# A change to a kernel

A Trainium2 kernel in raw Bass. Each change is traced through the code before it is run; then its result is given, and at the end why.

## The inputs

From the reference program:

~~~python
kernel_name = 'mk_decoder_postln_d1_seqx_r4_422b66'
~~~

The reference program's inputs, by name, type and shape:

~~~text
x: float32 [16, 128, 1024]
ctx_4096: float32 [16, 128, 1024]
L0_attn_W_in: float32 [4096, 1024]
L0_attn_conv_w: float32 [2048, 4]
L0_attn_conv_b: float32 [2048]
L0_attn_W_x: float32 [96, 2048]
L0_attn_W_dt: float32 [2048, 64]
L0_attn_b_dt: float32 [2048]
L0_attn_A_log: float32 [2048, 16]
L0_attn_D: float32 [2048]
L0_attn_W_out: float32 [1024, 2048]
L0_xattn_Wq: float32 [512, 128]
L0_xattn_Wk: float32 [512, 128]
L0_xattn_Wv: float32 [512, 128]
L0_xattn_Wo: float32 [128, 512]
L0_xattn_bo: float32 [128]
L0_xattn_g: float32 [1, 128, 1]
L0_ffn_router_w: float32 [4, 1024]
L0_ffn_A: float32 [4, 16, 1024]
L0_ffn_B: float32 [4, 1024, 16]
~~~

## The kernel

This version passes the check below. Parts that the changes do not touch are left out, as marked.

~~~python
from contextlib import ExitStack
import numpy as np
import concourse.bass as bass
from concourse import mybir
ALU = mybir.AluOpType
ACT = mybir.ActivationFunctionType
F32 = mybir.dt.float32
AX_X = mybir.AxisListType.X
LN_EXP_SET = "natural_log_exp_and_others"
SILU_SET = "silu_and_others"
P = 128
BATCH, SEQ, H = 16, 128, 1024
TOK = BATCH * SEQ
D_IN, N, R = 2048, 16, 64
DT = D_IN // P
KC = H // P
GB = 4
GT = GB * SEQ
NG = TOK // GT
QD = 4
NQ = DT // QD
TT = TOK // P
SS = R + 2 * N
HEADS, DH = 8, 64
HID = HEADS * DH
OT = HID // P
NT = H // P
NE, ER = 4, 16
RA = NE + NE * ER
SLOTS = NT + 3
KEY_SLOTS = (3, 5, 7, 9)
HALF = 512
LN_EPS, RMS_EPS = 1e-5, 1e-6
GATE_STEPS = 12
X_MM, CONV, SS_ADD = 8, 8, 4
T_DONE, SCAN, ACCD, R_ADD, FIN1, FIN, Z_MM, BM = 13, 2, 2, 2, 2, 5, 2, 13
ONE = 1
SEMS = """const_loaded xt_loaded0 xt_loaded1 xt_loaded2 xt_loaded3 pool_const rows_set bdt_loaded a_exp a_neg x_mm conv_base conv_tap conv_done u_done
# ... lines 39 to 42 left out
ln_ok x1_stored
p2_const ph_mm ph_ok gs_ok cn_loaded ct_loaded x1_loaded xres_loaded out_stored
k_mm k_max k_neg k_exp et_mm et_ok g_mm g_ok rk1 rk2 mt_mm mt_ok
q_mm q_max q_sub q_exp q_sum q_rec q_norm qt_mm qs_ok out_mm ob_ok sq_ok
ssq_mm ssq_max ssq_pow dg_ok bc_mm y2a y2_ok l2_stats l2_aggr l2_eps l2_rstd x2_ok x2t_mm x2t_ok
ra_mm gate_step lg_neg gate_exp mg_ok mgt_mm mgt_ok delta_mm x3_add x3_ok""".split()
def program(nc, a, out):
    u_d = nc.dram_tensor("u_scratch", (DT, P, TOK), F32, kind="Internal").ap()
    b_d = nc.dram_tensor("b_scratch", (N, TOK), F32, kind="Internal").ap()
    x1_d = nc.dram_tensor("x1_scratch", (NG + 1, GB, P, H), F32, kind="Internal").ap()
    with ExitStack() as ctx:
        def sb(name, shape):
            return ctx.enter_context(nc.sbuf_tensor(name, shape, F32))
        S = {name: ctx.enter_context(nc.semaphore(name)) for name in SEMS}
        arena = sb("arena", [P, 43008])
        def at(off, *dims):
            v = arena[:, off:off + int(np.prod(dims))]
            if len(dims) == 1:
                return v
            names = "abcd"[:len(dims)]
            return v.rearrange("p (%s) -> p %s" % (" ".join(names), " ".join(names)),
                               **dict(zip(names[1:], dims[1:])))
# ... lines 65 to 90 left out
        mt = at(12800, OT, P)
        qe = at(13312, NT, HID)
        qs = at(17408, OT, H)
        ob = at(21504, H)
        sq = at(22528, H)
        dg = at(23552, NT, P)
        x2 = at(24576, H)
        x2T = at(25600, KC, P)
        mg = at(26624, P)
        mgT = at(26752, P)
        x3 = at(26880, H)
# ... lines 102 to 106 left out
        rat = at(32000, KC, RA)
        bful = at(32544, H)
# ... lines 109 to 116 left out
        ident = sb("ident", [P, P])
        ones = sb("ones", [P, P])
        mhalf = sb("mhalf", [P, 3 * TT])
# ... lines 120 to 123 left out
        bov = sb("bov", [P, 2])
        gs = sb("gs", [P, 1])
# ... lines 126 to 129 left out
        qm = sb("qm", [P, 2, HEADS])
        qz = sb("qz", [P, 2, HEADS])
        qr = sb("qr", [P, 2, HEADS])
        rn = sb("rn", [P, NT])
        lg = sb("lg", [P, NE])
        nlm = sb("nlm", [P, 1])
        lex = sb("lex", [P, NE])
# ... lines 137 to 143 left out
        banks = [ctx.enter_context(nc.psum_tensor(f"banks{i}", [P, 2 * HALF], F32)) for i in range(4)]
        def bank(i):
            return banks[i // 2][:, (i % 2) * HALF:(i % 2 + 1) * HALF]
        def following(g, q):
            return (g, q + 1) if q < NQ - 1 else (g + 1, 0)
        def by_seq(ap):
            return ap.rearrange("p (b t) -> p b t", b=GB)
# ... lines 151 to 155 left out
        def sync_tile(sp, mp, par):
            m = 2 * mp + par
            sp.wait_ge(S["x_mm"], 4 * m - 4 + X_MM)
            sp.wait_ge(S["conv_done"], 4 * m - 4 + CONV)
            sp.dma_start(wxc[par], a["WinX"][bass.ds(m, 1)].rearrange("a p k -> (a p) k"))\
                .then_inc(S[f"wx_loaded{par}"], 16)
        def sync_store_u(sp, mp, par):
            m = 2 * mp + par
            sp.wait_ge(S["u_done"], 4 * m + 4)
            sp.dma_start(u_d[bass.ds(m, 1)].rearrange("a p t -> (a p) t"), ust[par])\
                .then_inc(S[f"u_stored{par}"], 16)
# ... lines 167 to 174 left out
            def gate_weights(i):
                sp.wait_ge(S["z_mm"], 4 * s + i - 1 + Z_MM)
                sp.dma_start(wz[i % 2], a["WinZ"][QD * q + i]).then_inc(S[f"wz_loaded{i % 2}"], 16)
# ... lines 178 to 196 left out
        def sync_store(sp, b):
            sp.wait_ge(S["x3_ok"], b + 1)
            sp.dma_start(out[bass.ds(b, 1)].rearrange("a p h -> (a p) h"), x3)\
                .then_inc(S["out_stored"], 16)
        def sync_context(sp, b):
            sp.wait_ge(S["k_mm"], 4 * b)
            sp.dma_start(cn, a["ctx"][bass.ds(b, 1)].rearrange("a p n -> (a p) n"))\
                .then_inc(S["cn_loaded"], 16)
# ... lines 205 to 217 left out
        def pe_dt(pe, g, q, i):
            d = QD * q + i
            nc.tensor.matmul(bank(4 + i % 2), wdt[:, d * P:(d + 1) * P], tsb[:, bass.ds(g * GT, GT)],
                             start=True, stop=True).then_inc(S["dt_mm"], 1)
# ... lines 222 to 233 left out
        def pe_step(pe, g, q, last=False):
# ... lines 235 to 237 left out
            for n in range(N):
                U = N * s + n
# ... lines 240 to 288 left out
        def pe_keys(pe, b, o):
            if o == 0:
                pe.wait_ge(S["cn_loaded"], 16 * b + 16)
            else:
                pe.wait_ge(S["k_exp"], 4 * b + o)
            for h in range(2):
                last = nc.tensor.matmul(bank(2 + h), wk[:, o * P:(o + 1) * P],
                                        cn[:, h * HALF:(h + 1) * HALF], start=True, stop=True)
            last.then_inc(S["k_mm"], 1)
        def pe_keys_turn(pe, b, t):
            if t == 0:
                pe.wait_ge(S["k_exp"], 4 * b + 4)
                pe.wait_ge(S["qs_ok"], 8 * b)
            elif t == 1:
                pe.wait_ge(S["mt_ok"], b)
            else:
                pe.wait_ge(S["et_ok"], 8 * b + t - 1)
            dst = bank(4 + 2 * (t % 2))
            for o in range(OT):
                last = nc.tensor.transpose(dst[:, o * P:(o + 1) * P], ek[:, o, t * P:(t + 1) * P],
                                           ident[:, :])
            last.then_inc(S["et_mm"], 1)
        def pe_context(pe, b, ts):
            if ts[0] == 0:
                pe.wait_ge(S["ct_loaded"], 16 * b + 16)
                pe.wait_ge(S["et_ok"], 8 * b + 8)
            for t in ts:
                last = nc.tensor.matmul(bank(6), cT[:, t, :], ekT[:, t, :], start=(t == 0),
                                        stop=(t == NT - 1))
            if ts[-1] == NT - 1:
                last.then_inc(S["g_mm"], 1)
        def pe_values(pe, b):
            pe.wait_ge(S["g_ok"], b + 1)
            for h in range(HEADS):
                rows = slice(DH * (h % 2), DH * (h % 2 + 1))
                last = nc.tensor.matmul(bank(6)[rows, (h // 2) * P:(h // 2 + 1) * P],
                                        gT[:, h * DH:(h + 1) * DH], ph[:, h, :], start=True, stop=True)
            last.then_inc(S["mt_mm"], 1)
        def pe_query(pe, b, t):
            if t == 0:
                pe.wait_ge(S["x1_loaded"], 16 * b + 16)
            pe.wait_ge(S["q_sub"], 8 * b + max(t - 1, 0))
            nc.tensor.matmul(bank(t % 2), x1[:, t * P:(t + 1) * P], wq, start=True, stop=True)\
                .then_inc(S["q_mm"], 1)
        def pe_query_turn(pe, b, r):
            pe.wait_ge(S["q_norm"], 8 * b + r + 1)
            if r == 0:
                pe.wait_ge(S["et_ok"], 8 * b + 7)
            else:
                pe.wait_ge(S["qs_ok"], 8 * b + r)
            for o in range(OT):
                last = nc.tensor.transpose(bank(4)[:, o * P:(o + 1) * P], qe[:, r, o * P:(o + 1) * P],
                                           ident[:, :])
            last.then_inc(S["qt_mm"], 1)
        def pe_sequence(pe, b, keys, tail):
            for t in range(SLOTS):
                if t < NT:
                    pe_query(pe, b, t)
                if t < 4:
                    pe_keys_turn(pe, b, 2 * t)
                    pe_keys_turn(pe, b, 2 * t + 1)
                if tail and t in PE_TAIL:
                    PE_TAIL[t](pe, b - 1)
                if keys and t in KEY_SLOTS:
                    pe_keys(pe, b + 1, KEY_SLOTS.index(t))
                if 4 <= t < 8:
                    pe_context(pe, b, (2 * t - 8, 2 * t - 7))
                if t >= 3:
# ... lines 357 to 359 left out
        def pe_attend(pe, b, h):
            if h == 0:
                pe.wait_ge(S["mt_ok"], b + 1)
                pe.wait_ge(S["qs_ok"], 8 * b + 8)
                pe.wait_ge(S["x3_add"], 2 * b + ONE)
            else:
                pe.wait_ge(S["sq_ok"], 2 * b + 1)
            for o in range(OT):
                last = nc.tensor.matmul(bank(5), mt[:, o, :], qs[:, o, h * HALF:(h + 1) * HALF],
                                        start=(o == 0), stop=(o == OT - 1))
            last.then_inc(S["out_mm"], 1)
        def pe_squares(pe, b):
            pe.wait_ge(S["sq_ok"], 2 * b + 2)
            pe.wait_ge(S["mgt_ok"], b + ONE)
            for t in range(NT):
                last = nc.tensor.matmul(bank(7)[:, t:t + 1], sq[:, t * P:(t + 1) * P], ones[:, 0:1],
                                        start=True, stop=True)
            last.then_inc(S["ssq_mm"], 1)
        def pe_norm(pe, b, h):
            if h == 0:
                pe.wait_ge(S["dg_ok"], b + 1 + ONE)
                pe.wait_ge(S["sq_ok"], 2 * b + 2)
            else:
                pe.wait_ge(S["y2a"], 2 * b + 1)
            nc.tensor.matmul(bank(5), ones[:, :], dg[:, 4 * h:4 * h + 4, :].rearrange("p a c -> p (a c)"),
                             start=True, stop=True).then_inc(S["bc_mm"], 1)
        def pe_x2_turn(pe, b, h):
            if h == 0:
                pe.wait_ge(S["x2_ok"], b + 1)
                pe.wait_ge(S["y2a"], 2 * b + 2)
            else:
                pe.wait_ge(S["x2t_ok"], 2 * b + 1)
            for k in range(4):
                last = nc.tensor.transpose(bank(5)[:, k * P:(k + 1) * P],
                                           x2[:, h * HALF + k * P:h * HALF + (k + 1) * P], ident[:, :])
            last.then_inc(S["x2t_mm"], 1)
        def pe_router(pe, b):
            pe.wait_ge(S["x2t_ok"], 2 * b + 2)
            for k in range(KC):
                last = nc.tensor.matmul(bank(7)[:, P:P + RA], x2T[:, k, :], rat[:, k, :], start=(k == 0),
                                        stop=(k == KC - 1))
            last.then_inc(S["ra_mm"], 1)
        def pe_gated(pe, b):
            pe.wait_ge(S["mg_ok"], b + 1)
            nc.tensor.transpose(bank(7)[:, 2 * P:3 * P], mg, ident[:, :]).then_inc(S["mgt_mm"], 1)
        def pe_experts(pe, b, h):
            if h == 0:
                pe.wait_ge(S["mgt_ok"], b + 1 + ONE)
                pe.wait_ge(S["x2t_ok"], 2 * b + 2)
            else:
                pe.wait_ge(S["x3_add"], 2 * b + 1 + ONE)
            nc.tensor.matmul(bank(5), mgT, bful[:, h * HALF:(h + 1) * HALF], start=True, stop=True)\
                .then_inc(S["delta_mm"], 1)
        PE_TAIL = {
            0: lambda pe, b: pe_attend(pe, b, 0),
            1: lambda pe, b: (pe_attend(pe, b, 1), pe_squares(pe, b)),
            2: lambda pe, b: pe_norm(pe, b, 0),
            3: lambda pe, b: pe_norm(pe, b, 1),
            5: lambda pe, b: pe_x2_turn(pe, b, 0),
            6: lambda pe, b: pe_x2_turn(pe, b, 1),
            7: pe_router,
            8: pe_gated,
            9: lambda pe, b: pe_experts(pe, b, 0),
            10: lambda pe, b: pe_experts(pe, b, 1),
        }
        def act_softplus(act, g, q, tiles):
            s = NQ * g + q
            if tiles[0] == 0:
                act.wait_ge(S["dtu_ok"], s + ONE)
            for i in tiles:
                d = dt[q % 2][:, i, :]
                act.wait_ge(S["dt_mm"], 4 * s + i + 1)
                nc.scalar.activation(d, bank(4 + i % 2), ACT.Abs).then_inc(S["dt_abs"], 1)
                act.wait_ge(S["dt_abs"], 4 * s + i + 1)
                nc.scalar.activation(d, d, ACT.Exp, scale=-1.0).then_inc(S["dt_exp"], 1)
                act.wait_ge(S["dt_exp"], 4 * s + i + 1)
                nc.scalar.activation(d, d, ACT.Ln, bias=1.0).then_inc(S["dt_ln"], 1)
        def act_step(act, g, q, last=False):
            s = NQ * g + q
# ... lines 439 to 459 left out
        def act_keys(act, b, o):
            act.wait_ge(S["k_neg"], 4 * b + o + 1)
            if o == 0:
                act.wait_ge(S["et_mm"], 8 * b)
                act.wait_ge(S["rk1"], b)
            nc.scalar.activation(ek[:, o, :], banks[1][:, :], ACT.Exp, bias=nkm[:, o:o + 1],
                                 accum_out=ksum[:, o:o + 1]).then_inc(S["k_exp"], 1)
        def act_sequence(act, b, keys, tail):
            for t in range(SLOTS):
# ... lines 469 to 482 left out
                if t >= 3:
                    r = t - 3
                    act.wait_ge(S["qt_mm"], 8 * b + r + 1)
                    if r == 0:
                        act.wait_ge(S["out_mm"], 2 * b)
                    nc.scalar.activation(qs[:, :, r * P:(r + 1) * P],
                                         bank(4).rearrange("p (o n) -> p o n", o=OT), ACT.Copy)\
                        .then_inc(S["qs_ok"], 1)
                if t == 7:
                    act.wait_ge(S["g_mm"], b + 1)
                    act.wait_ge(S["mt_mm"], b)
                    nc.scalar.activation(gT, bank(6), ACT.Copy).then_inc(S["g_ok"], 1)
        def act_attended(act, b, h):
            half = slice(h * HALF, (h + 1) * HALF)
            act.wait_ge(S["out_mm"], 2 * b + h + 1)
            if h == 0:
                act.wait_ge(S["y2_ok"], b)
                act.wait_ge(S["ssq_mm"], b)
            nc.scalar.activation(ob[:, half], bank(5), ACT.Identity, bias=bov[:, 0:1])\
                .then_inc(S["ob_ok"], 1)
            nc.scalar.activation(sq[:, half], bank(5), ACT.Square, bias=bov[:, 0:1]).then_inc(S["sq_ok"], 1)
        def act_x2_turned(act, b, h):
            act.wait_ge(S["x2t_mm"], 2 * b + h + 1)
            if h == 0:
                act.wait_ge(S["ra_mm"], b)
            nc.scalar.activation(x2T[:, 4 * h:4 * h + 4, :], bank(5).rearrange("p (k t) -> p k t", k=4),
                                 ACT.Copy).then_inc(S["x2t_ok"], 1)
        def act_gate(act, b):
            act.wait_ge(S["lg_neg"], b + 1)
            nc.scalar.activation(lex[:, :], lg[:, :], ACT.Exp, bias=nlm[:, :]).then_inc(S["gate_exp"], 1)
        def act_gated_turned(act, b):
            act.wait_ge(S["mgt_mm"], b + 1)
            nc.scalar.activation(mgT, bank(7)[:, 2 * P:3 * P], ACT.Copy).then_inc(S["mgt_ok"], 1)
        ACT_TAIL = {
            0: lambda act, b: act_attended(act, b, 0),
            1: lambda act, b: act_attended(act, b, 1),
            5: lambda act, b: act_x2_turned(act, b, 0),
            6: lambda act, b: act_x2_turned(act, b, 1),
            7: act_gate,
            8: act_gated_turned,
        }
        def pool_rstd(pool, g):
            pool.wait_ge(S["ln_eps"], g + 1)
            nc.gpsimd.tensor_tensor(ve1[:, :], ve1[:, :], mhalf[:, 0:GB], ALU.pow).then_inc(S["ln_rstd"], 1)
        def pool_sequence(pool, b, tail):
            for t in range(NT):
                if tail and t == 2:
                    pool_norm(pool, b - 1)
                pool.wait_ge(S["q_rec"], 8 * b + t + 1)
                v = qe[:, t, :].rearrange("p (h d) -> p h d", h=HEADS)
                nc.gpsimd.tensor_tensor(v, v, qr[:, t % 2, :][:, :, None].broadcast_to([P, HEADS, DH]),
                                        ALU.mult).then_inc(S["q_norm"], 1)
                if tail and t == 3:
                    pool_rstd2(pool, b - 1, 0)
            if tail:
                pool_rstd2(pool, b - 1, 1)
        def pool_norm(pool, b):
            pool.wait_ge(S["ssq_max"], b + 1)
            nc.gpsimd.tensor_tensor(rn[:, :], rn[:, :], mhalf[:, 0:NT], ALU.pow).then_inc(S["ssq_pow"], 1)
            pool.wait_ge(S["ssq_pow"], b + 1)
            pool.wait_ge(S["bc_mm"], 2 * b + ONE)
            nc.gpsimd.tensor_tensor(dg, ident[:, :][:, None, :].broadcast_to([P, NT, P]),
                                    rn[:, :][:, :, None].broadcast_to([P, NT, P]), ALU.mult)\
                .then_inc(S["dg_ok"], 1)
        def pool_rstd2(pool, b, k):
            pool.wait_ge(S["l2_eps"], 2 * b + k + 1)
            nc.gpsimd.tensor_tensor(ve1[:, 0:1], ve1[:, 0:1], mhalf[:, 0:1], ALU.pow)\
                .then_inc(S["l2_rstd"], 1)
        def dve_dt(dve, g, q, tiles):
            s = NQ * g + q
            for i in tiles:
                d = dt[q % 2][:, i, :]
                dve.wait_ge(S["dt_ln"], 4 * s + i + 1)
                nc.vector.scalar_tensor_tensor(d, bank(4 + i % 2), 0.0, d, ALU.max, ALU.add)\
                    .then_inc(S["dt_ok"], 1)
        def dve_scan(dve, g, q, n, i):
            U = N * (NQ * g + q) + n
            if i == 0:
                dve.wait_ge(S["bm_ok"], U + 1 + BM)
            dve.wait_ge(S["exp_ok"], 4 * U + i + 1)
            h = hb[n % 4][:, i * GT:(i + 1) * GT]
            nc.vector.tensor_tensor_scan(h, bank(i % 2), h, 0.0, ALU.mult, ALU.add)\
                .then_inc(S["scan_ok"], 1)
# ... lines 566 to 580 left out
        def dve_out(dve, s, c):
            v = rbuf[:, c // 2, (c % 2) * HALF:(c % 2 + 1) * HALF]
            dve.wait_ge(S["o_mm"], 8 * s + c + 1 + ONE)
            dve.wait_ge(S["r_added"], 8 * s + R_ADD)
            nc.vector.tensor_tensor(v, bank(6 + c % 2), v, ALU.add).then_inc(S["r_added"], 1)
# ... lines 586 to 599 left out
        def dve_ln_apply(dve, g):
            dve.wait_ge(S["ln_rstd"], g + 1)
            for t in range(GB):
                nc.vector.tensor_scalar(rbuf[:, t, :], rbuf[:, t, :], mv1[:, t, 0:1], ve1[:, t:t + 1],
                                        ALU.subtract, ALU.mult).then_inc(S["ln_ok"], 1)
        def dve_group(dve, g, last):
            dve.wait_ge(S["acc_ok"], 64 * 4 * g + ACCD)
            nc.vector.tensor_copy(cg[:, :, :], cbt[:, bass.ds(GB * g, GB), :]).then_inc(S["cg_ok"], 1)
            for q in range(NQ):
                dve_step(dve, g, q, last and q == NQ - 1)
# ... lines 610 to 633 left out
            def skip(i):
                dve.wait_ge(S["yt_mm"], 4 * s + i + 1 + ONE)
                nc.vector.scalar_tensor_tensor(yq[:, i, :], uq[q % 2][:, i, :],
                                               dsk[:, QD * q + i:QD * q + i + 1], bank(4 + i % 2),
                                               ALU.mult, ALU.add).then_inc(S["fin1"], 1)
# ... lines 639 to 645 left out
        def dve_keys(dve, b, o):
            dve.wait_ge(S["k_mm"], 4 * b + o + 1)
            nc.vector.tensor_reduce(km[:, o:o + 1], banks[1][:, :], AX_X, ALU.max).then_inc(S["k_max"], 1)
            dve.wait_ge(S["k_max"], 4 * b + o + 1)
            if o == 0:
                dve.wait_ge(S["k_exp"], 4 * b)
            nc.vector.tensor_scalar(nkm[:, o:o + 1], km[:, o:o + 1], -1.0, None, ALU.mult)\
                .then_inc(S["k_neg"], 1)
        def dve_keys_scale(dve, b):
            dve.wait_ge(S["k_exp"], 4 * b + 4)
            nc.vector.reciprocal(rk[:, :], ksum[:, :]).then_inc(S["rk1"], 1)
            dve.wait_ge(S["rk1"], b + 1)
            nc.vector.tensor_scalar(rk[:, :], rk[:, :], DH ** -0.5, None, ALU.mult).then_inc(S["rk2"], 1)
# ... lines 659 to 665 left out
        def dve_sequence(dve, b, keys, tail):
            def start(t):
                ps = bank(t % 2).rearrange("p (h d) -> p h d", h=HEADS)
                dve.wait_ge(S["q_mm"], 8 * b + t + 1)
                nc.vector.tensor_reduce(qm[:, t % 2, :], ps, AX_X, ALU.max).then_inc(S["q_max"], 1)
                dve.wait_ge(S["q_max"], 8 * b + t + 1)
                if tail:
                    dve.wait_ge(S["qt_mm"], 8 * b - 7 + t)
                nc.vector.tensor_tensor(qe[:, t, :].rearrange("p (h d) -> p h d", h=HEADS), ps,
                                        qm[:, t % 2, :][:, :, None].broadcast_to([P, HEADS, DH]),
                                        ALU.subtract).then_inc(S["q_sub"], 1)
            def denominator(t):
                dve.wait_ge(S["q_exp"], 8 * b + t + 1)
                nc.vector.tensor_reduce(qz[:, t % 2, :], qe[:, t, :].rearrange("p (h d) -> p h d", h=HEADS),
                                        AX_X, ALU.add).then_inc(S["q_sum"], 1)
                dve.wait_ge(S["q_sum"], 8 * b + t + 1)
                if t >= 2:
                    dve.wait_ge(S["q_norm"], 8 * b + t - 1)
                nc.vector.reciprocal(qr[:, t % 2, :], qz[:, t % 2, :]).then_inc(S["q_rec"], 1)
            for t in range(SLOTS):
                if t < NT:
                    start(t)
                if 1 <= t <= NT:
                    denominator(t - 1)
                if t == 8:
                    dve_values(dve, b)
                if tail and t in DVE_TAIL:
                    DVE_TAIL[t](dve, b - 1)
                if t == 2:
                    dve_keys_scale(dve, b)
                if keys and t in KEY_SLOTS:
                    dve_keys(dve, b + 1, KEY_SLOTS.index(t))
        def dve_squares(dve, b):
            dve.wait_ge(S["ssq_mm"], b + 1)
            dve.wait_ge(S["dg_ok"], b + ONE)
            nc.vector.tensor_scalar(rn[:, :], bank(7)[:, 0:NT], 1e-24, None, ALU.max)\
                .then_inc(S["ssq_max"], 1)
        def dve_norm_stats(dve, b, k, src):
            for h in range(2):
                nc.vector.bn_stats(st1[:, 0, h, :], src[:, h * HALF:(h + 1) * HALF])\
                    .then_inc(S["l2_stats"], 1)
            dve.wait_ge(S["l2_stats"], 4 * b + 2 * k + 2)
            nc.vector.memset(idle[:, :], 0.0)
            nc.vector.bn_aggr(mv1[:, 0, :], st1[:, 0, :, :].rearrange("p a s -> p (a s)"))\
                .then_inc(S["l2_aggr"], 1)
            dve.wait_ge(S["l2_aggr"], 2 * b + k + 1)
            nc.vector.tensor_scalar(ve1[:, 0:1], mv1[:, 0, 1:2], LN_EPS, None, ALU.add)\
                .then_inc(S["l2_eps"], 1)
        def dve_norm_apply(dve, b, k, src, dst, done):
            dve.wait_ge(S["l2_rstd"], 2 * b + k + 1)
            nc.vector.tensor_scalar(dst, src, mv1[:, 0, 0:1], ve1[:, 0:1], ALU.subtract, ALU.mult)\
                .then_inc(S[done], 1)
        def dve_scaled(dve, b, h):
            half = slice(h * HALF, (h + 1) * HALF)
            dve.wait_ge(S["bc_mm"], 2 * b + h + 1 + ONE)
            dve.wait_ge(S["ob_ok"], 2 * b + 2)
            dve.wait_ge(S["gs_ok"], 1)
            nc.vector.scalar_tensor_tensor(ob[:, half], ob[:, half], gs[:, 0:1], bank(5), ALU.mult,
                                           ALU.mult).then_inc(S["y2a"], 1)
        def dve_second_sum(dve, b):
            dve.wait_ge(S["y2a"], 2 * b + 2)
            dve.wait_ge(S["xres_loaded"], 16 * b + 16)
            dve.wait_ge(S["x3_add"], 2 * b + ONE)
            nc.vector.tensor_tensor(x2, ob, xres, ALU.add).then_inc(S["y2_ok"], 1)
            dve.wait_ge(S["y2_ok"], b + 1)
            dve_norm_stats(dve, b, 0, x2)
        def dve_second_norm(dve, b):
            dve_norm_apply(dve, b, 0, x2, x2, "x2_ok")
        def dve_gates(dve, b):
            step = [0]
            def small(ins):
                step[0] += 1
                ins.then_inc(S["gate_step"], 1)
                dve.wait_ge(S["gate_step"], GATE_STEPS * b + step[0])
            ra = bank(7)[:, P:P + RA]
            of_j = lg[:, :][:, None, :].broadcast_to([P, NE, NE])
            of_e = lg[:, :][:, :, None].broadcast_to([P, NE, NE])
            dve.wait_ge(S["ra_mm"], b + 1)
            small(nc.vector.tensor_copy(lg[:, :], ra[:, 0:NE]))
            small(nc.vector.tensor_reduce(nlm[:, :], lg[:, :], AX_X, ALU.max))
            nc.vector.tensor_scalar(nlm[:, :], nlm[:, :], -1.0, None, ALU.mult).then_inc(S["lg_neg"], 1)
            small(nc.vector.tensor_tensor(cgt[:, :, :], of_j, of_e, ALU.is_gt))
            small(nc.vector.tensor_tensor(cge[:, :, :], of_j, of_e, ALU.is_ge))
# ... lines 749 to 759 left out
                                    gate[:, :][:, :, None].broadcast_to([P, NE, ER]), ALU.mult)\
                .then_inc(S["mg_ok"], 1)
            assert step[0] == GATE_STEPS
        def dve_third_sum(dve, b, h):
            half = slice(h * HALF, (h + 1) * HALF)
            dve.wait_ge(S["delta_mm"], 2 * b + h + 1)
            if h == 0:
                dve.wait_ge(S["out_stored"], 16 * b + ONE)
            nc.vector.tensor_tensor(x3[:, half], bank(5), x2[:, half], ALU.add).then_inc(S["x3_add"], 1)
            if h == 1:
                dve.wait_ge(S["x3_add"], 2 * b + 2 + ONE)
                dve_norm_stats(dve, b, 1, x3)
                dve_norm_apply(dve, b, 1, x3, x3, "x3_ok")
        DVE_TAIL = {
            2: dve_squares,
            3: lambda dve, b: dve_scaled(dve, b, 0),
            4: lambda dve, b: (dve_scaled(dve, b, 1), dve_second_sum(dve, b)),
            5: dve_second_norm,
            7: dve_gates,
            9: lambda dve, b: dve_third_sum(dve, b, 0),
            10: lambda dve, b: dve_third_sum(dve, b, 1),
        }
        block = ctx.enter_context(nc.Block())
        @block.sync
        def _(sp):
            for name in ("out_stored", "u_stored0", "u_stored1"):
                sp.sem_inc(S[name], ONE)
            for i in range(NG):
                sp.dma_start(xT[:, :, i * GT:(i + 1) * GT], a["xT"][:, :, i * GT:(i + 1) * GT])\
                    .then_inc(S[f"xt_loaded{i}"], 16)
                if i == 0:
                    sync_tile(sp, 0, 0)
                    for dst, name in consts0:
                        sp.dma_start(dst, a[name]).then_inc(S["const_loaded"], 16)
            sync_tile(sp, 0, 1)
            sp.wait_ge(S["rows_set"], 1)
            sp.dma_start(wdt[96:97, :], a["b_dt"]).then_inc(S["bdt_loaded"], 16)
            with nc.sync.Fori(1, DT // 2) as mp:
                for par in range(2):
                    sync_tile(sp, mp, par)
                    sync_store_u(sp, mp - 1, par)
            for par in range(2):
                sync_store_u(sp, DT // 2 - 1, par)
            sp.wait_ge(S["bt_rows"], TT // 4)
            sp.dma_start(b_d[:, :], tsb[R:R + N, :]).then_inc(S["b_stored"], 16)
            sp.wait_ge(S["b_stored"], 16)
            sp.wait_ge(S["u_stored0"], 8 * 16 + ONE)
            sp.wait_ge(S["u_stored1"], 8 * 16 + ONE)
            sp.wait_ge(S["phase0_c"], 1)
            sp.wait_ge(S["bt_mm"], TT // 4)
            with nc.sync.Fori(0, NG) as g:
                for q in range(NQ):
                    sync_step(sp, g, q)
            sp.wait_ge(S["o_mm"], 8 * NG * NQ + ONE)
            sp.dma_start(wo, a["WoutT"][NQ - 1]).then_inc(S["wo_loaded"], 16)
            sp.wait_ge(S["ln_ok"], GB * (NG + 1))
            sp.dma_start(x1_d[NG].rearrange("b p h -> p b h"), rbuf[:, :, :]).then_inc(S["x1_stored"], 16)
            sp.wait_ge(S["x1_stored"], 16 * (NG + 1))
            sp.wait_ge(S["o_mm"], 8 * (NG * NQ + 1) + ONE)
            for dst, name in consts2:
                sp.dma_start(dst, a[name]).then_inc(S["p2_const"], 16)
            sync_context(sp, 0)
            for b in range(2):
                sync_seq(sp, b)
            with nc.sync.Fori(2, BATCH - 1) as b:
                sync_seq(sp, b, store=b - 2)
            sync_seq(sp, BATCH - 1, store=BATCH - 3, context=False)
            sync_store(sp, BATCH - 2)
            sync_store(sp, BATCH - 1)
            sp.wait_ge(S["out_stored"], 16 * BATCH + ONE)
        @block.tensor
        def _(pe):
            pe.sem_inc(S["x_mm"], X_MM)
            for name in ("ss_mm", "o_mm", "yt_mm", "bc_mm"):
                pe.sem_inc(S[name], ONE)
            pe.sem_inc(S["t_done"], T_DONE)
            pe.sem_inc(S["z_mm"], Z_MM)
            def through_wx(mp, par):
                m = 2 * mp + par
                for j in range(4):
                    pe.wait_ge(S["u_done"], 4 * m + j + 1)
                    pe.wait_ge(S["ss_added"], 4 * m + j + 1)
                    for i in range(4):
                        t = 4 * j + i
                        last = nc.tensor.matmul(bank(4 + j)[:, i * SS:(i + 1) * SS],
                                                ust[par][:, t * P:(t + 1) * P],
                                                wxT[:, bass.ds(m, 1), :].rearrange("p a s -> p (a s)"),
                                                start=True, stop=True)
                    last.then_inc(S["ss_mm"], 1)
            pe.wait_ge(S["const_loaded"], C0)
            with nc.tensor.Fori(0, DT // 2) as mp:
# ... lines 851 to 903 left out
                PE_TAIL[t](pe, BATCH - 1)
        @block.scalar
        def _(act):
            for name in ("mgt_ok",):
                act.sem_inc(S[name], ONE)
            act.wait_ge(S["const_loaded"], C0)
            act.preload_act_table_set(LN_EXP_SET)
            nc.scalar.activation(a_sb[:, :, :], a_sb[:, :, :], ACT.Exp).then_inc(S["a_exp"], 1)
            act.preload_act_table_set(SILU_SET)
            with nc.scalar.Fori(0, DT // 2) as mp:
                for x in range(8):
                    par, tg = divmod(x, 4)
                    m = 2 * mp + par
                    count = 8 * mp + x + 1
                    act.wait_ge(S["x_mm"], count + X_MM)
                    nc.scalar.activation(cv[x % 2], bank(tg), ACT.Identity, bias=wxc[par][:, H + 4:H + 5],
                                         scale=wxc[par][:, H + 3:H + 4])\
                        .then_inc(S["conv_base"], 1)
                    if tg == 0:
                        act.wait_ge(S[f"u_stored{par}"], 16 * mp + ONE)
                        act.wait_ge(S["ss_mm"], 8 * mp + ONE)
                    act.wait_ge(S["conv_done"], count + CONV)
                    nc.scalar.activation(ust[par][:, tg * GT:(tg + 1) * GT], cv[x % 2], ACT.Silu)\
                        .then_inc(S["u_done"], 1)
            act.preload_act_table_set(LN_EXP_SET)
            act.wait_ge(S["da_zero"], 1)
            act.wait_ge(S["a_neg"], 1)
            act_softplus(act, 0, 0, range(QD))
            with nc.scalar.Fori(0, NG - 1) as g:
                for q in range(NQ):
                    act_step(act, g, q)
            for q in range(NQ):
                act_step(act, NG - 1, q, last=(q == NQ - 1))
            act.wait_ge(S["p2_const"], C2)
            for o in range(OT):
                act_keys(act, 0, o)
            act_sequence(act, 0, keys=True, tail=False)
            with nc.scalar.Fori(1, BATCH - 1) as b:
                act_sequence(act, b, keys=True, tail=True)
            act_sequence(act, BATCH - 1, keys=False, tail=True)
            for t in sorted(ACT_TAIL):
                ACT_TAIL[t](act, BATCH - 1)
        @block.gpsimd
        def _(pool):
            pool.sem_inc(S["bm_ok"], BM)
            for name in ("dtu_ok", "dg_ok"):
                pool.sem_inc(S[name], ONE)
            nc.gpsimd.memset(ident[:, :], 0.0)
            nc.gpsimd.memset(ones[:, :], 1.0)
            nc.gpsimd.memset(mhalf[:, :], -0.5)
            nc.gpsimd.memset(rbuf[:, :, :], 0.0)
            nc.gpsimd.memset(upper[:, :, :], 0.0)
            nc.gpsimd.memset(lower[:, :, :], 0.0).then_inc(S["phase0_zero"], 1)
            pool.wait_ge(S["phase0_zero"], 1)
            for e in range(NE):
                if e < NE - 1:
                    nc.gpsimd.memset(upper[:, e, e + 1:NE], 1.0)
                if e > 0:
                    nc.gpsimd.memset(lower[:, e, 0:e], 1.0)
            nc.gpsimd.affine_select(out=ident[:, :], in_=ident[:, :], compare_op=ALU.not_equal, fill=1.0,
                                    base=0, pattern=[[-1, P]], channel_multiplier=1)\
                .then_inc(S["pool_const"], 1)
            pool.wait_ge(S["ss_mean"], 2)
            flat3 = ss3[:, :, :].rearrange("p a t -> p (a t)")
            nc.gpsimd.tensor_tensor(flat3, flat3, mhalf[:, :], ALU.pow).then_inc(S["ss_rstd"], 1)
            nc.gpsimd.memset(yq, 0.0).then_inc(S["phase0_zero"], 1)
            with nc.gpsimd.Fori(0, NG) as g:
                for q in range(NQ):
                    s = NQ * g + q
                    pool.wait_ge(S["dt_ok"], 4 * s + 4)
                    pool.wait_ge(S[f"u_loaded{q % 2}"], 16 * (2 * g + q // 2 + 1))
                    pool.wait_ge(S["bm_ok"], N * s + BM)
                    nc.gpsimd.tensor_tensor(dtu, dt[q % 2], uq[q % 2], ALU.mult).then_inc(S["dtu_ok"], 1)
                    pool.wait_ge(S["dtu_ok"], s + 1 + ONE)
                    for n in range(N):
                        if q == 0 and n % 4 == 0:
                            pool.wait_ge(S[f"brep_loaded{n // 4}"], 16 * g + 16)
                        pool.wait_ge(S["t_done"], 4 * (N * s + n) - 12 + T_DONE)
                        nc.gpsimd.tensor_tensor(
                            hb[n % 4].rearrange("p (i t) -> p i t", i=QD), dtu,
                            brep[:, n:n + 1, :].broadcast_to([P, QD, GT]), ALU.mult)\
                            .then_inc(S["bm_ok"], 1)
                        if q == 1 and n == 4:
                            pool_rstd(pool, g)
            pool_rstd(pool, NG)
            pool.wait_ge(S["o_mm"], 8 * (NG * NQ + 1) + ONE)
            pool_sequence(pool, 0, tail=False)
            with nc.gpsimd.Fori(1, BATCH) as b:
                pool_sequence(pool, b, tail=True)
            pool_norm(pool, BATCH - 1)
            pool_rstd2(pool, BATCH - 1, 0)
            pool_rstd2(pool, BATCH - 1, 1)
        @block.vector
        def _(dve):
# ... lines 998 to 1078 left out
            dve.wait_ge(S["p2_const"], C2)
            nc.vector.memset(bful[NE * ER:P, :], 0.0).then_inc(S["rows_set"], 1)
            nc.vector.memset(mg[:, NE * ER:P], 0.0).then_inc(S["rows_set"], 1)
            dve.wait_ge(S["ph_mm"], 1)
            nc.vector.tensor_copy(ph, banks[0][:, :].rearrange("p (h c) -> p h c", h=HEADS))\
                .then_inc(S["ph_ok"], 1)
            nc.vector.tensor_scalar(gs[:, :], bov[:, 1:2], float(np.sqrt(SEQ)), None, ALU.mult)\
                .then_inc(S["gs_ok"], 1)
            for o in range(OT):
                dve_keys(dve, 0, o)
            dve_sequence(dve, 0, keys=True, tail=False)
            with nc.vector.Fori(1, BATCH - 1) as b:
# ... lines 1091 to 1129 left out
def kernel(**inputs):
# ... lines 1131 to 1134 left out
    aps = {k[3:]: nc.dram_tensor(k, v.shape, mybir.dt.from_np(v.dtype), kind="ExternalInput").ap()
           for k, v in arrays.items()}
    out = nc.dram_tensor("out", (BATCH, SEQ, H), F32, kind="ExternalOutput").ap()
# ... lines 1138 to 1141 left out
~~~

## The check

Each version is built for the chip and then run in the instruction-level simulator with its race detector on. The run must end, and the outputs must be finite and agree with the reference within bounds. A version can fail by a data race, a semaphore race, a deadlock, NaN or inf, wrong values, a read of memory that it has not written, or a refusal by the build. The simulator fills memory that was never written with NaN and refuses most reads of bytes that still belong to an earlier tile.

## Change 1, to the kernel above

~~~diff
--- before.py
+++ after.py
@@ -43,8 +43,8 @@
 ln_ok x1_stored
 p2_const ph_mm ph_ok gs_ok cn_loaded ct_loaded x1_loaded xres_loaded out_stored
 k_mm k_max k_neg k_exp et_mm et_ok g_mm g_ok rk1 rk2 mt_mm mt_ok
-q_mm q_max q_sub q_exp q_sum q_rec q_norm qt_mm qs_ok out_mm ob_ok sq_ok
-ssq_mm ssq_max ssq_pow dg_ok bc_mm y2a y2_ok l2_stats l2_aggr l2_eps l2_rstd x2_ok x2t_mm x2t_ok
+q_mm q_max q_sub q_exp q_sum q_rec q_norm qt_mm qs_ok out_mm sq_ok
+ssq_mm ssq_ln rnorm_ok y2a y2_ok l2_stats l2_aggr l2_eps l2_rstd x2_ok x2t_mm x2t_ok
 ra_mm gate_step lg_neg gate_exp mg_ok mgt_mm mgt_ok delta_mm x3_add x3_ok""".split()
 def program(nc, a, out):
     u_d = nc.dram_tensor("u_scratch", (DT, P, TOK), F32, kind="Internal").ap()
@@ -93,7 +93,7 @@
         qs = at(17408, OT, H)
         ob = at(21504, H)
         sq = at(22528, H)
-        dg = at(23552, NT, P)
+        rnorm = at(23552, H)
         x2 = at(24576, H)
         x2T = at(25600, KC, P)
         mg = at(26624, P)
@@ -130,7 +130,7 @@
         qm = sb("qm", [P, 2, HEADS])
         qz = sb("qz", [P, 2, HEADS])
         qr = sb("qr", [P, 2, HEADS])
-        rn = sb("rn", [P, NT])
+        gb = sb("gb", [P, 1])
         lg = sb("lg", [P, NE])
         nlm = sb("nlm", [P, 1])
         lex = sb("lex", [P, NE])
@@ -344,13 +344,13 @@
             for t in range(SLOTS):
                 if t < NT:
                     pe_query(pe, b, t)
+                if keys and t in KEY_SLOTS:
+                    pe_keys(pe, b + 1, KEY_SLOTS.index(t))
                 if t < 4:
                     pe_keys_turn(pe, b, 2 * t)
                     pe_keys_turn(pe, b, 2 * t + 1)
                 if tail and t in PE_TAIL:
                     PE_TAIL[t](pe, b - 1)
-                if keys and t in KEY_SLOTS:
-                    pe_keys(pe, b + 1, KEY_SLOTS.index(t))
                 if 4 <= t < 8:
                     pe_context(pe, b, (2 * t - 8, 2 * t - 7))
                 if t >= 3:
@@ -361,66 +361,45 @@
             if h == 0:
                 pe.wait_ge(S["mt_ok"], b + 1)
                 pe.wait_ge(S["qs_ok"], 8 * b + 8)
-                pe.wait_ge(S["x3_add"], 2 * b + ONE)
-            else:
-                pe.wait_ge(S["sq_ok"], 2 * b + 1)
+            pe.wait_ge(S["x3_add"], 2 * b + h + ONE)
             for o in range(OT):
-                last = nc.tensor.matmul(bank(5), mt[:, o, :], qs[:, o, h * HALF:(h + 1) * HALF],
+                last = nc.tensor.matmul(bank(5 + 2 * h), mt[:, o, :], qs[:, o, h * HALF:(h + 1) * HALF],
                                         start=(o == 0), stop=(o == OT - 1))
             last.then_inc(S["out_mm"], 1)
-        def pe_squares(pe, b):
-            pe.wait_ge(S["sq_ok"], 2 * b + 2)
-            pe.wait_ge(S["mgt_ok"], b + ONE)
-            for t in range(NT):
-                last = nc.tensor.matmul(bank(7)[:, t:t + 1], sq[:, t * P:(t + 1) * P], ones[:, 0:1],
-                                        start=True, stop=True)
-            last.then_inc(S["ssq_mm"], 1)
-        def pe_norm(pe, b, h):
-            if h == 0:
-                pe.wait_ge(S["dg_ok"], b + 1 + ONE)
-                pe.wait_ge(S["sq_ok"], 2 * b + 2)
-            else:
-                pe.wait_ge(S["y2a"], 2 * b + 1)
-            nc.tensor.matmul(bank(5), ones[:, :], dg[:, 4 * h:4 * h + 4, :].rearrange("p a c -> p (a c)"),
-                             start=True, stop=True).then_inc(S["bc_mm"], 1)
-        def pe_x2_turn(pe, b, h):
-            if h == 0:
-                pe.wait_ge(S["x2_ok"], b + 1)
-                pe.wait_ge(S["y2a"], 2 * b + 2)
-            else:
-                pe.wait_ge(S["x2t_ok"], 2 * b + 1)
-            for k in range(4):
-                last = nc.tensor.transpose(bank(5)[:, k * P:(k + 1) * P],
-                                           x2[:, h * HALF + k * P:h * HALF + (k + 1) * P], ident[:, :])
-            last.then_inc(S["x2t_mm"], 1)
+        def pe_squares(pe, b, h):
+            pe.wait_ge(S["sq_ok"], 2 * b + h + 1)
+            nc.tensor.matmul(bank(5 + 2 * h), ones[:, :], sq[:, h * HALF:(h + 1) * HALF],
+                             start=True, stop=True).then_inc(S["ssq_mm"], 1)
+        def pe_x2_turn(pe, b):
+            pe.wait_ge(S["x2_ok"], b + 1)
+            pe.wait_ge(S["ssq_ln"], 2 * b + 2)
+            for k in range(KC):
+                last = nc.tensor.transpose(bank(5 + 2 * (k // 4))[:, k % 4 * P:(k % 4 + 1) * P],
+                                           x2[:, k * P:(k + 1) * P], ident[:, :])
+                if k % 4 == 3:
+                    last.then_inc(S["x2t_mm"], 1)
         def pe_router(pe, b):
             pe.wait_ge(S["x2t_ok"], 2 * b + 2)
             for k in range(KC):
-                last = nc.tensor.matmul(bank(7)[:, P:P + RA], x2T[:, k, :], rat[:, k, :], start=(k == 0),
+                last = nc.tensor.matmul(bank(5)[:, 0:RA], x2T[:, k, :], rat[:, k, :], start=(k == 0),
                                         stop=(k == KC - 1))
             last.then_inc(S["ra_mm"], 1)
         def pe_gated(pe, b):
             pe.wait_ge(S["mg_ok"], b + 1)
-            nc.tensor.transpose(bank(7)[:, 2 * P:3 * P], mg, ident[:, :]).then_inc(S["mgt_mm"], 1)
-        def pe_experts(pe, b, h):
-            if h == 0:
-                pe.wait_ge(S["mgt_ok"], b + 1 + ONE)
-                pe.wait_ge(S["x2t_ok"], 2 * b + 2)
-            else:
-                pe.wait_ge(S["x3_add"], 2 * b + 1 + ONE)
-            nc.tensor.matmul(bank(5), mgT, bful[:, h * HALF:(h + 1) * HALF], start=True, stop=True)\
-                .then_inc(S["delta_mm"], 1)
+            nc.tensor.transpose(bank(7)[:, 0:P], mg, ident[:, :]).then_inc(S["mgt_mm"], 1)
+        def pe_experts(pe, b):
+            pe.wait_ge(S["mgt_ok"], b + 1)
+            for h in range(2):
+                nc.tensor.matmul(bank(5 + 2 * h), mgT, bful[:, h * HALF:(h + 1) * HALF], start=True,
+                                 stop=True).then_inc(S["delta_mm"], 1)
         PE_TAIL = {
             0: lambda pe, b: pe_attend(pe, b, 0),
-            1: lambda pe, b: (pe_attend(pe, b, 1), pe_squares(pe, b)),
-            2: lambda pe, b: pe_norm(pe, b, 0),
-            3: lambda pe, b: pe_norm(pe, b, 1),
-            5: lambda pe, b: pe_x2_turn(pe, b, 0),
-            6: lambda pe, b: pe_x2_turn(pe, b, 1),
-            7: pe_router,
-            8: pe_gated,
-            9: lambda pe, b: pe_experts(pe, b, 0),
-            10: lambda pe, b: pe_experts(pe, b, 1),
+            1: lambda pe, b: pe_attend(pe, b, 1),
+            2: lambda pe, b: (pe_squares(pe, b, 0), pe_squares(pe, b, 1)),
+            5: pe_x2_turn,
+            6: pe_router,
+            7: pe_gated,
+            8: pe_experts,
         }
         def act_softplus(act, g, q, tiles):
             s = NQ * g + q
@@ -496,38 +475,47 @@
             half = slice(h * HALF, (h + 1) * HALF)
             act.wait_ge(S["out_mm"], 2 * b + h + 1)
             if h == 0:
+                act.wait_ge(S["gs_ok"], 2)
                 act.wait_ge(S["y2_ok"], b)
-                act.wait_ge(S["ssq_mm"], b)
-            nc.scalar.activation(ob[:, half], bank(5), ACT.Identity, bias=bov[:, 0:1])\
-                .then_inc(S["ob_ok"], 1)
-            nc.scalar.activation(sq[:, half], bank(5), ACT.Square, bias=bov[:, 0:1]).then_inc(S["sq_ok"], 1)
-        def act_x2_turned(act, b, h):
-            act.wait_ge(S["x2t_mm"], 2 * b + h + 1)
-            if h == 0:
-                act.wait_ge(S["ra_mm"], b)
-            nc.scalar.activation(x2T[:, 4 * h:4 * h + 4, :], bank(5).rearrange("p (k t) -> p k t", k=4),
-                                 ACT.Copy).then_inc(S["x2t_ok"], 1)
+                act.wait_ge(S["ssq_mm"], 2 * b)
+            nc.scalar.activation(sq[:, half], bank(5 + 2 * h), ACT.Square, bias=bov[:, 0:1])
+            nc.scalar.activation(ob[:, half], bank(5 + 2 * h), ACT.Identity, bias=gb[:, 0:1],
+                                 scale=gs[:, 0:1]).then_inc(S["sq_ok"], 1)
+        def act_norm(act, b):
+            act.wait_ge(S["y2a"], b)
+            for h in range(2):
+                act.wait_ge(S["ssq_mm"], 2 * b + h + 1)
+                nc.scalar.activation(rnorm[:, h * HALF:(h + 1) * HALF], bank(5 + 2 * h), ACT.Ln)\
+                    .then_inc(S["ssq_ln"], 1)
+            act.wait_ge(S["ssq_ln"], 2 * b + 2)
+            nc.scalar.activation(rnorm, rnorm, ACT.Exp, scale=-0.5).then_inc(S["rnorm_ok"], 1)
+        def act_x2_turned(act, b):
+            for h in range(2):
+                act.wait_ge(S["x2t_mm"], 2 * b + h + 1)
+                if h == 0:
+                    act.wait_ge(S["ra_mm"], b)
+                nc.scalar.activation(x2T[:, 4 * h:4 * h + 4, :],
+                                     bank(5 + 2 * h).rearrange("p (k t) -> p k t", k=4), ACT.Copy)\
+                    .then_inc(S["x2t_ok"], 1)
         def act_gate(act, b):
             act.wait_ge(S["lg_neg"], b + 1)
             nc.scalar.activation(lex[:, :], lg[:, :], ACT.Exp, bias=nlm[:, :]).then_inc(S["gate_exp"], 1)
         def act_gated_turned(act, b):
             act.wait_ge(S["mgt_mm"], b + 1)
-            nc.scalar.activation(mgT, bank(7)[:, 2 * P:3 * P], ACT.Copy).then_inc(S["mgt_ok"], 1)
+            nc.scalar.activation(mgT, bank(7)[:, 0:P], ACT.Copy).then_inc(S["mgt_ok"], 1)
         ACT_TAIL = {
             0: lambda act, b: act_attended(act, b, 0),
             1: lambda act, b: act_attended(act, b, 1),
-            5: lambda act, b: act_x2_turned(act, b, 0),
-            6: lambda act, b: act_x2_turned(act, b, 1),
-            7: act_gate,
-            8: act_gated_turned,
+            2: act_norm,
+            5: act_x2_turned,
+            6: act_gate,
+            7: act_gated_turned,
         }
         def pool_rstd(pool, g):
             pool.wait_ge(S["ln_eps"], g + 1)
             nc.gpsimd.tensor_tensor(ve1[:, :], ve1[:, :], mhalf[:, 0:GB], ALU.pow).then_inc(S["ln_rstd"], 1)
         def pool_sequence(pool, b, tail):
             for t in range(NT):
-                if tail and t == 2:
-                    pool_norm(pool, b - 1)
                 pool.wait_ge(S["q_rec"], 8 * b + t + 1)
                 v = qe[:, t, :].rearrange("p (h d) -> p h d", h=HEADS)
                 nc.gpsimd.tensor_tensor(v, v, qr[:, t % 2, :][:, :, None].broadcast_to([P, HEADS, DH]),
@@ -536,14 +524,6 @@
                     pool_rstd2(pool, b - 1, 0)
             if tail:
                 pool_rstd2(pool, b - 1, 1)
-        def pool_norm(pool, b):
-            pool.wait_ge(S["ssq_max"], b + 1)
-            nc.gpsimd.tensor_tensor(rn[:, :], rn[:, :], mhalf[:, 0:NT], ALU.pow).then_inc(S["ssq_pow"], 1)
-            pool.wait_ge(S["ssq_pow"], b + 1)
-            pool.wait_ge(S["bc_mm"], 2 * b + ONE)
-            nc.gpsimd.tensor_tensor(dg, ident[:, :][:, None, :].broadcast_to([P, NT, P]),
-                                    rn[:, :][:, :, None].broadcast_to([P, NT, P]), ALU.mult)\
-                .then_inc(S["dg_ok"], 1)
         def pool_rstd2(pool, b, k):
             pool.wait_ge(S["l2_eps"], 2 * b + k + 1)
             nc.gpsimd.tensor_tensor(ve1[:, 0:1], ve1[:, 0:1], mhalf[:, 0:1], ALU.pow)\
@@ -695,11 +675,6 @@
                     dve_keys_scale(dve, b)
                 if keys and t in KEY_SLOTS:
                     dve_keys(dve, b + 1, KEY_SLOTS.index(t))
-        def dve_squares(dve, b):
-            dve.wait_ge(S["ssq_mm"], b + 1)
-            dve.wait_ge(S["dg_ok"], b + ONE)
-            nc.vector.tensor_scalar(rn[:, :], bank(7)[:, 0:NT], 1e-24, None, ALU.max)\
-                .then_inc(S["ssq_max"], 1)
         def dve_norm_stats(dve, b, k, src):
             for h in range(2):
                 nc.vector.bn_stats(st1[:, 0, h, :], src[:, h * HALF:(h + 1) * HALF])\
@@ -715,15 +690,11 @@
             dve.wait_ge(S["l2_rstd"], 2 * b + k + 1)
             nc.vector.tensor_scalar(dst, src, mv1[:, 0, 0:1], ve1[:, 0:1], ALU.subtract, ALU.mult)\
                 .then_inc(S[done], 1)
-        def dve_scaled(dve, b, h):
-            half = slice(h * HALF, (h + 1) * HALF)
-            dve.wait_ge(S["bc_mm"], 2 * b + h + 1 + ONE)
-            dve.wait_ge(S["ob_ok"], 2 * b + 2)
-            dve.wait_ge(S["gs_ok"], 1)
-            nc.vector.scalar_tensor_tensor(ob[:, half], ob[:, half], gs[:, 0:1], bank(5), ALU.mult,
-                                           ALU.mult).then_inc(S["y2a"], 1)
         def dve_second_sum(dve, b):
-            dve.wait_ge(S["y2a"], 2 * b + 2)
+            dve.wait_ge(S["rnorm_ok"], b + 1)
+            dve.wait_ge(S["sq_ok"], 2 * b + 2)
+            nc.vector.scalar_tensor_tensor(ob, rnorm, 1e12, ob, ALU.min, ALU.mult).then_inc(S["y2a"], 1)
+            dve.wait_ge(S["y2a"], b + 1)
             dve.wait_ge(S["xres_loaded"], 16 * b + 16)
             dve.wait_ge(S["x3_add"], 2 * b + ONE)
             nc.vector.tensor_tensor(x2, ob, xres, ALU.add).then_inc(S["y2_ok"], 1)
@@ -737,7 +708,7 @@
                 step[0] += 1
                 ins.then_inc(S["gate_step"], 1)
                 dve.wait_ge(S["gate_step"], GATE_STEPS * b + step[0])
-            ra = bank(7)[:, P:P + RA]
+            ra = bank(5)[:, 0:RA]
             of_j = lg[:, :][:, None, :].broadcast_to([P, NE, NE])
             of_e = lg[:, :][:, :, None].broadcast_to([P, NE, NE])
             dve.wait_ge(S["ra_mm"], b + 1)
@@ -760,24 +731,23 @@
                                     gate[:, :][:, :, None].broadcast_to([P, NE, ER]), ALU.mult)\
                 .then_inc(S["mg_ok"], 1)
             assert step[0] == GATE_STEPS
-        def dve_third_sum(dve, b, h):
-            half = slice(h * HALF, (h + 1) * HALF)
-            dve.wait_ge(S["delta_mm"], 2 * b + h + 1)
-            if h == 0:
-                dve.wait_ge(S["out_stored"], 16 * b + ONE)
-            nc.vector.tensor_tensor(x3[:, half], bank(5), x2[:, half], ALU.add).then_inc(S["x3_add"], 1)
-            if h == 1:
-                dve.wait_ge(S["x3_add"], 2 * b + 2 + ONE)
-                dve_norm_stats(dve, b, 1, x3)
-                dve_norm_apply(dve, b, 1, x3, x3, "x3_ok")
+        def dve_third_sum(dve, b):
+            dve.wait_ge(S["out_stored"], 16 * b + ONE)
+            for h in range(2):
+                half = slice(h * HALF, (h + 1) * HALF)
+                dve.wait_ge(S["delta_mm"], 2 * b + h + 1)
+                nc.vector.tensor_tensor(x3[:, half], bank(5 + 2 * h), x2[:, half], ALU.add)\
+                    .then_inc(S["x3_add"], 1)
+        def dve_third_stats(dve, b):
+            dve.wait_ge(S["x3_add"], 2 * b + 2 + ONE)
+            dve_norm_stats(dve, b, 1, x3)
         DVE_TAIL = {
-            2: dve_squares,
-            3: lambda dve, b: dve_scaled(dve, b, 0),
-            4: lambda dve, b: (dve_scaled(dve, b, 1), dve_second_sum(dve, b)),
-            5: dve_second_norm,
-            7: dve_gates,
-            9: lambda dve, b: dve_third_sum(dve, b, 0),
-            10: lambda dve, b: dve_third_sum(dve, b, 1),
+            3: dve_second_sum,
+            4: dve_second_norm,
+            6: dve_gates,
+            8: dve_third_sum,
+            9: dve_third_stats,
+            10: lambda dve, b: dve_norm_apply(dve, b, 1, x3, x3, "x3_ok"),
         }
         block = ctx.enter_context(nc.Block())
         @block.sync
@@ -830,7 +800,7 @@
         @block.tensor
         def _(pe):
             pe.sem_inc(S["x_mm"], X_MM)
-            for name in ("ss_mm", "o_mm", "yt_mm", "bc_mm"):
+            for name in ("ss_mm", "o_mm", "yt_mm"):
                 pe.sem_inc(S[name], ONE)
             pe.sem_inc(S["t_done"], T_DONE)
             pe.sem_inc(S["z_mm"], Z_MM)
@@ -904,8 +874,6 @@
                 PE_TAIL[t](pe, BATCH - 1)
         @block.scalar
         def _(act):
-            for name in ("mgt_ok",):
-                act.sem_inc(S[name], ONE)
             act.wait_ge(S["const_loaded"], C0)
             act.preload_act_table_set(LN_EXP_SET)
             nc.scalar.activation(a_sb[:, :, :], a_sb[:, :, :], ACT.Exp).then_inc(S["a_exp"], 1)
@@ -946,7 +914,7 @@
         @block.gpsimd
         def _(pool):
             pool.sem_inc(S["bm_ok"], BM)
-            for name in ("dtu_ok", "dg_ok"):
+            for name in ("dtu_ok",):
                 pool.sem_inc(S[name], ONE)
             nc.gpsimd.memset(ident[:, :], 0.0)
             nc.gpsimd.memset(ones[:, :], 1.0)
@@ -990,7 +958,6 @@
             pool_sequence(pool, 0, tail=False)
             with nc.gpsimd.Fori(1, BATCH) as b:
                 pool_sequence(pool, b, tail=True)
-            pool_norm(pool, BATCH - 1)
             pool_rstd2(pool, BATCH - 1, 0)
             pool_rstd2(pool, BATCH - 1, 1)
         @block.vector
@@ -1084,6 +1051,8 @@
                 .then_inc(S["ph_ok"], 1)
             nc.vector.tensor_scalar(gs[:, :], bov[:, 1:2], float(np.sqrt(SEQ)), None, ALU.mult)\
                 .then_inc(S["gs_ok"], 1)
+            dve.wait_ge(S["gs_ok"], 1)
+            nc.vector.tensor_tensor(gb[:, :], gs[:, :], bov[:, 0:1], ALU.mult).then_inc(S["gs_ok"], 1)
             for o in range(OT):
                 dve_keys(dve, 0, o)
             dve_sequence(dve, 0, keys=True, tail=False)
~~~

### Trace

1. The hunks, in order.
- SEMS: `ob_ok`, `ssq_max`, `ssq_pow`, `dg_ok` and `bc_mm` go; `ssq_ln` and `rnorm_ok` come.
- Arena: `dg` at 23552 becomes `rnorm`, H floats. `rn` [P,8] becomes `gb` [P,1].
- `pe_sequence`: `pe_keys` (banks 2, 3) moves ahead of the key turns and the tail.
- `pe_attend`: writes bank 5 for h=0 and bank 7 for h=1; its wait becomes `x3_add >= 2b + h + ONE` for both halves.
- `pe_squares`: ones times `sq`, per half, banks 5 and 7. `pe_norm` goes. `pe_x2_turn` does both halves. The router uses bank 5, gated bank 7, experts 5 and 7. PE_TAIL is shortened.
- ACT: `act_attended` writes `sq`, then a scaled `ob`; `act_norm` does Ln and Exp; the turned copy changes banks and the gated copy its columns.
- Pool: `pool_norm` goes.
- DVE: `dve_squares` and `dve_scaled` go; `dve_second_sum` takes min and mult; `dve_third_sum` is split; DVE_TAIL is renumbered.
- Preludes: the `bc_mm`, `mgt_ok` and `dg_ok` pre-increments go; `gb` is computed with a second `gs_ok`.

2. Arena and small buffers. `rnorm` covers 23552 to 24575 and `x2` starts at 24576, so nothing overlaps. `gb` replaces a larger buffer. No space question arises.

3. Are removed names still used in printed lines? `ob_ok` was waited on in `dve_scaled`, `bc_mm` in `pool_norm` and `dve_scaled`, `dg_ok` in `pe_norm` and `dve_squares`; all are removed with their users. `mgt_ok` loses its ONE, and `pe_experts` now waits for `b + 1` against one increment per b. That agrees.

4. Is `gb` ready before ACT reads it? DVE computes `gs` (`gs_ok` 1), waits for 1, then computes `gb` (`gs_ok` 2). ACT does `act.wait_ge(S["gs_ok"], 2)`. Only two increments exist, both from DVE in order, and 2 needs both. Closed.

5. Does the moved `pe_keys` overwrite banks 2 and 3 too early? For `pe_keys(b+1, 0)` in slot 3, the last reader of those banks is `act_keys(b, 3)`, whose `k_exp` count is 4b+4. PE waited for that in `pe_keys_turn(b, 0)`, slot 0. Later o wait for `k_exp >= 4(b+1)+o`. The `ek` rewrite by `act_keys(b+1, 0)` waits for `et_mm >= 8(b+1)`, so key turns 6 and 7 must have finished reading; they do not wait for the new `k_exp`. No cycle shows in the printed lines. The placement inside `sync_seq` and `act_sequence` is left out.

6. `pe_attend`. The tail at b=1 runs `PE_TAIL[0](pe, 0)` in slot 0 and `PE_TAIL[1](pe, 0)` in slot 1.
What does `x3_add` hold then? The pre-increment is in left-out DVE lines, so its size must follow from printed waits. `dve_third_stats` waits for `2b + 2 + ONE` before reading both halves of x3, with two increments per batch; the old `dve_third_sum` did the same at h == 1. That wait covers both halves only when the start is ONE = 1. A start of 2 would have let the old `bn_stats` read the second half while its write was unwaited, and the old `pe_experts` wait `2b + 1 + ONE` would not have protected bank 5. A start of 0 would never satisfy the old batch 0 wait for 1 in `pe_attend`, nor that for 3 in the third sum. So the start is 1.
- `pe_attend(0, 0)`: waits for 0 + 0 + 1 = 1. Value 1, passes.
- `pe_attend(0, 1)`: waits for 0 + 1 + 1 = 2. Value 1.

7. Who can raise `x3_add` to 2? The only printed increment is in `dve_third_sum(0)`, h=0, after `dve.wait_ge(S["delta_mm"], 1)`. `delta_mm` comes from `pe_experts(0)`, slot 8 of the same PE stream. PE stands in slot 1 at the wait and cannot reach slot 8.
The DVE side is blocked too: `dve_second_sum(0)` in slot 3 needs `rnorm_ok` 1, from `act_norm`, which needs `ssq_mm` 1 and 2, from `pe_squares` in PE slot 2. ACT's `act_attended(0, 1)` needs `out_mm` 2, which is the blocked matmul itself. The cycle closes on every schedule.

8. Could the threshold be right for a later batch? For b=7: batches 0 to 6 give 1 + 14 = 15; half 0 asks for 15, half 1 asks for 16. For b=15: 31 is held and half 1 asks for 32. Half 1 always asks for its own batch's third sum. The old h=1 branch asked only for `sq_ok >= 2b + 1`, which the current batch's first half supplied.

9. The remaining places, briefly. `act_attended` writes `sq` without an increment, then `ob` with `sq_ok`, and PE reads `sq` after `sq_ok`. The Trainium skill's PSUM page calls the ScalarE queue strict FIFO, which orders the queue; whether a later completion also covers the earlier write is not stated there in so many words. The point is possible at most, and half 1 is never reached anyway.

10. PSUM reuse. `pe_squares(h)` overwrites the bank after `sq_ok` 2b+h+1, which is on the last read of that bank. `pe_x2_turn` waits for `ssq_ln` 2b+2, the Ln reads of both banks. The router waits for `x2t_ok` 2b+2. Gated writes bank 7 after `mg_ok`, after the same copies. Experts write bank 5 after `mgt_ok`, which follows DVE's `ra` reads through `mg_ok`. Accesses are ordered by bank.

11. Buffer reuse and operands. `sq` is rewritten after `ssq_mm` 2b and `ob` after `y2_ok` b. `rnorm` is rewritten after `y2a` b, the increment of its reader. Ln and Exp share the `natural_log_exp_and_others` set. `dve_second_sum` has two SBUF inputs, both starting at partition 0. All are legal.

12. Weighing. Earlier phases are unchanged, and the batch 0 sequence has `tail=False`, so the first new tail work runs at b=1. Half 0 of the attention passes and half 1 waits for a value only its own descendants produce. That is certain on any schedule, ahead of the mere possibility in step 9. The forecast is a deadlock at `pe_attend(0, 1)`, with PE waiting for `x3_add >= 2` at 1.

Verdict before the run: it deadlocks (chance of passing: 3 in 100).

### Result

The version deadlocked.

~~~text
DeadlockException: Deadlock detected!
simulate(): machine quiescent with 29 timeline(s) still parked — deadlock:
  Core 0: DVE waits for PE, PE waits for DVE.
  The program has branches, so an instruction said to be still to come may never run.
  Core 0: DVE is stuck at I-14495 (TensorReduce, kernel.py:650): q_mm (Sem190) is 10 and must be >= 11. PE I-5540 (Matmult, ker
~~~

## Trying a fix

Step 7 of the trace found this fault. DVE's `q_mm` wait for 11 with the value at 10 is batch 1, t=2; PE issued both queries through slot 1 and stopped in `pe_attend(0, 1)`. The message is cut in its PE part. The repaired `x3_add` wait must ask only for batches before b.

~~~diff
--- before.py
+++ after.py
@@ -362,5 +362,5 @@
                 pe.wait_ge(S["mt_ok"], b + 1)
                 pe.wait_ge(S["qs_ok"], 8 * b + 8)
-            pe.wait_ge(S["x3_add"], 2 * b + h + ONE)
+            pe.wait_ge(S["x3_add"], 2 * b + ONE)
             for o in range(OT):
                 last = nc.tensor.matmul(bank(5 + 2 * h), mt[:, o, :], qs[:, o, h * HALF:(h + 1) * HALF],
~~~

With `2 * b + ONE`, both halves wait for the third sums of all earlier batches, which hold the last reads of banks 5 and 7, and for nothing of batch b. PE can then reach slot 2 and `pe_squares`. The new risk is whatever the early stop hid: the `sq` write that only the later `sq_ok` covers, or the order of the left-out parts of `act_sequence`. The printed waits show no further cycle, so a pass is likely. Chance of passing: 92 in 100.

The patched version passed the check.

The pass confirms that a wait on earlier batches alone lets both halves go ahead. The patch cures the fault, takes back only the per-half term `h` and keeps the rest of the change. It adds no order beyond need: the wait of half 1 repeats that of half 0 in the same stream, and the two halves still use separate banks. The printed lines show no other place to mend. The patched version was not run on a chip.

## Why change 1 failed

An in-order stream must not wait for a count that its own later instruction has to cause. The rule comes from the code. Before the change, half 0 asked `x3_add` only for earlier batches, and half 1 asked `sq_ok` for what ACT makes from half 0 of the same batch. A chip would hang too, since its PE stream would stand at the same wait (not run).

The trace in hindsight. Steps 6 and 7 decided it, and step 8 rightly extends it to every batch. Step 7 does not name the wait at which DVE stops. It says "The DVE side is blocked too: `dve_second_sum(0)` in slot 3 needs `rnorm_ok` 1". That dependency exists, but DVE never gets there: it parks in slot 2, at `start(2)`. The start value 1 of `x3_add` was inferred from printed waits, since its pre-increment is left out; the deadlock and the pass both agree with it. Step 9's doubt about `sq` without its own increment also applies to the patched version, where the check raised nothing; the chip stays open. Step 5 left the placement in `act_sequence` and `sync_seq` unseen, and the pass shows no cycle there.

To carry over. When a bank-reuse wait gains a per-half term, compute the value asked for each half in the first batch and check that the waiting engine's own later instructions are not needed to produce it.
